# A change to a kernel

A Trainium2 kernel in raw Bass. Each change is traced through the code before it is run; then its result is given, and at the end why.

## The inputs

From the reference program:

~~~python
kernel_name = 'mk_sandwich_d1_jaxref_r8_4b8934'
~~~

The reference program's inputs, by name, type and shape:

~~~text
L0_attn_x: float32 [16, 512, 128]
L0_attn_W_qkv: float32 [384, 128]
L0_attn_conv_w: float32 [384, 1, 4]
L0_attn_W_z: float32 [128, 128]
L0_attn_W_b: float32 [16, 128]
L0_attn_W_a: float32 [16, 128]
L0_attn_dt_bias: float32 [16]
L0_attn_A_log: float32 [16]
L0_attn_W_out: float32 [128, 128]
L0_ffn_norm_scale: float32 [128]
L0_ffn_gate_w: float32 [128, 8]
L0_ffn_gate_b: float32 [8]
L0_ffn_mlp1_w: float32 [8, 128, 512]
L0_ffn_mlp1_b: float32 [8, 512]
L0_ffn_mlp2_w: float32 [8, 256, 128]
L0_ffn_mlp2_b: float32 [8, 128]
~~~

## The kernel

This version passes the check below. Parts that the changes do not touch are left out, as marked.

~~~python
from contextlib import ExitStack
import concourse.bass as bass
from concourse import mybir
F32 = mybir.dt.float32
F16 = mybir.dt.float16
BF16 = mybir.dt.bfloat16
I32 = mybir.dt.int32
ALU = mybir.AluOpType
ACT = mybir.ActivationFunctionType
AX = mybir.AxisListType
P = 128
EPS_LN = 1e-5
# ... lines 13 to 19 left out
def build_program(nc, x, W_qkv, conv_w, W_z, W_b, W_a, dt_bias, A_log, W_out,
                  norm_scale, gate_w, gate_b, mlp1_w, mlp1_b, mlp2_w, mlp2_b, out):
    NB, T, D = x.shape
    H = W_a.shape[0]
    HD = D // H
    K = conv_w.shape[2]
    E = mlp1_w.shape[0]
    HID = mlp2_w.shape[1]
    C = T // P
    N = NB * T
    NT = N // P
    TOP = 2
    W = P + 2
    REGION = N + P
    TILES = (TOP * N + E * (P - 1)) // P + 1
# ... lines 35 to 38 left out
    results = nc.dram_tensor("expert_results", [TOP * N, P], F32, kind="Internal").ap()
# ... lines 40 to 42 left out
    with ExitStack() as ctx:
        def sb(name, shape, dt=F32):
            return ctx.enter_context(nc.sbuf_tensor(name, shape, dt))
        def sem(name):
            return ctx.enter_context(nc.semaphore(name))
        def sems(names):
            return {n: sem(n) for n in names.split()}
        bank = [ctx.enter_context(nc.psum_tensor(f"bank{i}", [P, 512], F32)) for i in range(8)]
        B_T, B_P0, B_P1, B_N, B_B0, B_B1, B_O, B_W = bank
        X = sb("X", [P, NT, P])
# ... lines 53 to 96 left out
        def fence(eng, semaphore, n):
            if isinstance(n, int) and n <= 0:
                return
            eng.wait_ge(semaphore, n)
            eng.sem_inc(passed, 1)
        def after(eng, semaphore, n):
            if isinstance(n, int) and n <= 0:
                return
            eng.wait_ge(semaphore, n)
        with ExitStack() as stage:
            def st(name, shape, dt=F32):
                return stage.enter_context(nc.sbuf_tensor(name, shape, dt))
# ... lines 109 to 124 left out
            with nc.Block() as blk:
                @blk.sync
                def _(sp):
# ... lines 128 to 141 left out
                    for to, of in loads:
                        sp.dma_start(to, of).then_inc(s["w_in"], 16)
                    for q in range(4):
                        a, b = q * NT // 4, (q + 1) * NT // 4
                        sp.dma_start(X[:, a:b, :], xv[:, a:b, :]).then_inc(s["x_in"], 16)
                    sp.wait_ge(s["setup_dve"], 3)
                    sp.dma_start(b1p[1:2], b1l[:]).then_inc(s["bias_row"], 16)
                    sp.dma_start(b2p[1:2], b2l[:]).then_inc(s["bias_row"], 16)
                    sp.wait_ge(s["const_pool"], 2)
                    for n in range(SPARE):
                        a = E * REGION + n * P
                        sp.dma_start(rows[a:a + P, :], pad[:]).then_inc(s["bias_row"], 16)
                    sp.wait_ge(s["bias_row"], 16 * (2 + SPARE))
                    sp.wait_ge(s["w_in"], 16 * len(loads))
                    sp.wait_ge(s["x_in"], 64)
# ... lines 157 to 159 left out
                    def step(ins):
                        nonlocal n
                        n += 1
                        ins.then_inc(s["wstage"], 1)
# ... lines 164 to 206 left out
                def _(dve):
# ... lines 208 to 212 left out
                    dve.tensor_scalar(w1[:], w1[:], ns[:, 0:1], None, ALU.mult).then_inc(s["setup_dve"], 1)
# ... lines 214 to 216 left out
                    for h in range(2):
                        last = dve.tensor_copy(b1p[0:1, :, h * HID:(h + 1) * HID],
                                               b1[:, :, h:512:2])
                    last.then_inc(s["setup_dve"], 1)
                    dve.wait_ge(s["setup_dve"], 2)
                    dve.tensor_tensor(b2l[:], b2[:], b2p[0:1], ALU.subtract)
                    for h in range(2):
                        last = dve.tensor_tensor(b1l[:, :, h * HID:(h + 1) * HID], b1[:, :, h:512:2],
                                                 b1p[0:1, :, h * HID:(h + 1) * HID], ALU.subtract)
                    last.then_inc(s["setup_dve"], 1)
# ... lines 227 to 237 left out
                def _(act):
                    act.preload_act_table_set("natural_log_exp_and_others")
                    act.wait_ge(s["setup_dve"], 1)
                    for h in range(2):
                        act.activation(w1hi[:, :, h * HID:(h + 1) * HID], w1[:, :, h:512:2],
                                       ACT.Copy).then_inc(s["setup_act"], 1)
                    act.activation(w2hi[:], w2[:], ACT.Copy).then_inc(s["setup_act"], 1)
                    for j in range(K):
                        act.wait_ge(s["setup_pe"], j + 1)
                        act.activation(wchi[:, j], bank[j][:, 0:3 * P], ACT.Copy).then_inc(s["setup_act"], 1)
                    act.wait_ge(s["setup_pe"], K + 1)
                    act.activation(wphi[:], bank[4][:, 0:3 * P], ACT.Copy).then_inc(s["setup_act"], 1)
                    act.wait_ge(s["setup_pe"], K + 2)
                    act.activation(woT[:], bank[5][:, 0:P], ACT.Copy)
                    act.activation(hb[:], bank[5][:, P:P + 2], ACT.Copy).then_inc(s["setup_act"], 1)
# ... lines 253 to 255 left out
                    act.activation(negA[:], negA[:], ACT.Copy, scale=-1.0).then_inc(s["setup_act"], 1)
                @blk.tensor
                def _(pe):
                    pe.wait_ge(s["const_pool"], 3)
                    pe.wait_ge(s["setup_dve"], 1)
                    for j in range(K):
                        for g in range(3):
                            last = pe.transpose(bank[j][:, g * P:(g + 1) * P], wt[:, j, g, :], ident[:])
                        last.then_inc(s["setup_pe"], 1)
# ... lines 265 to 267 left out
                    pe.transpose(bank[4][:, 2 * P:3 * P], wz[:], ident[:]).then_inc(s["setup_pe"], 1)
# ... lines 269 to 271 left out
        with ExitStack() as stage:
            def st(name, shape, dt=F32):
                return stage.enter_context(nc.sbuf_tensor(name, shape, dt))
# ... lines 275 to 277 left out
            U = st("U", [P, C, P])
# ... lines 279 to 312 left out
            def F_dve_a(dve, n, p, b):
# ... lines 314 to 316 left out
                for c in range(C):
                    dve.bn_stats(stats[:, c, :], X[:, bass.ds(b * C + c, 1), :]).then_inc(s["f_stats"], 1)
# ... lines 319 to 321 left out
            def F_dve_b(dve, n, p, b):
                dve.wait_ge(s["f_rstd"], n)
                after(dve, s["f_uT"], n - 1)
                for c in range(C):
                    last = dve.tensor_scalar(U[:, c, :], X[:, bass.ds(b * C + c, 1), :], mv1[:, c, 0:1],
                                             rs1[:, c:c + 1], ALU.subtract, ALU.mult)
                last.then_inc(s["f_u"], 1)
            def F_dve_c(dve, n, p):
                dve.wait_ge(s["f_xhi"], n)
                after(dve, s["f_pz"], n - 2)
                dve.tensor_tensor(xlo[:, p, K - 1:], B_T[:], xhi[:, p, K - 1:], ALU.subtract).then_inc(s["f_xlo"], 1)
            def F_dve_v(dve, n, p):
                dve.wait_ge(s["f_sv"], n)
                dve.tensor_tensor(vs[:], B_P0[:], sg[0][:], ALU.mult).then_inc(s["f_vs"], 1)
                dve.wait_ge(s["f_vs"], n)
                dve.wait_ge(s["f_beta"], 2 * n)
                dve.tensor_tensor(vb[:], vs[:], beta[:], ALU.mult).then_inc(s["f_vb"], 1)
            def F_dve_k(dve, n, p):
                dve.wait_ge(s["f_sk"], n)
                dve.tensor_tensor(ks[:], B_P1[:], sg[1][:], ALU.mult).then_inc(s["f_ks"], 1)
            def F_dve_q(dve, n, p):
                dve.wait_ge(s["f_sq"], n)
                dve.tensor_tensor(qs[:], B_P0[:], sg[2][:], ALU.mult).then_inc(s["f_qs"], 1)
                dve.wait_ge(s["f_vhi"], n)
                dve.tensor_tensor(vlo[:, p], vb[:], vhi[:, p], ALU.subtract).then_inc(s["f_vlo"], 1)
            def F_dve_z(dve, n, p):
                dve.wait_ge(s["f_sz"], n)
                dve.tensor_tensor(zs[:, p], B_P1[:], sg[3][:], ALU.mult).then_inc(s["f_zs"], 1)
            def F_dve_kn(dve, n, p):
                dve.wait_ge(s["f_rk"], n)
                dve.tensor_tensor(kn[:, p], ks[:], rk[:], ALU.mult).then_inc(s["f_kn"], 1)
            def F_dve_qn(dve, n, p):
                dve.wait_ge(s["f_rq"], n)
                after(dve, s_qs, (n - 2) * HD)
                dve.tensor_tensor(qn[:, p], qs[:], rq[:], ALU.mult).then_inc(s["f_qn"], 1)
            def F_act(act, n, p):
# ... lines 358 to 361 left out
                act.activation(rs1[:], rs1[:], ACT.Exp, scale=-0.5).then_inc(s["f_rstd"], 1)
            def F_act_x(act, n, p):
                act.wait_ge(s["f_uT"], n)
                after(act, s["f_pz"], n - 2)
                act.activation(xhi[:, p, K - 1:], B_T[:], ACT.Copy).then_inc(s["f_xhi"], 1)
            def F_act_b(act, n, p):
# ... lines 368 to 372 left out
                act.activation(beta[:], B_P1[:], ACT.Exp, scale=-1.0).then_inc(s["f_eb"], 1)
# ... lines 374 to 378 left out
                act.activation(dec[:, p], dec[:, p], ACT.Exp, scale=negA[:, 0:1]).then_inc(s["f_dec"], 1)
                act.wait_ge(s["f_beta"], 2 * n - 1)
                act.activation(beta[:], beta[:], ACT.Exp, scale=-1.0).then_inc(s["f_beta"], 1)
            def sigmoid(act, n, ready, src, used, link, done, to):
                act.wait_ge(ready, n)
                after(act, used, n - 1)
                act.activation(to[:], src[:], ACT.Exp, scale=-1.0).then_inc(link, 1)
# ... lines 386 to 388 left out
                act.activation(to[:], to[:], ACT.Exp, scale=-1.0).then_inc(done, 1)
# ... lines 390 to 393 left out
            def F_act_q(act, n, p):
                act.wait_ge(s["f_vb"], n)
                after(act, s_bc[1], (n - 2) * (HD // 2))
                act.activation(vhi[:, p], vb[:], ACT.Copy).then_inc(s["f_vhi"], 1)
# ... lines 398 to 403 left out
            def F_act_nk(act, n, p):
# ... lines 405 to 411 left out
                act.activation(rk[:], rk[:], ACT.Exp, scale=-0.5).then_inc(s["f_rk"], 1)
            def F_act_nq(act, n, p):
# ... lines 414 to 417 left out
                act.activation(rq[:], rq[:], ACT.Exp, scale=-0.5, bias=epsc[:, 2:3]).then_inc(s["f_rq"], 1)
            def F_pe_a(pe, n, p):
                pe.wait_ge(s["f_u"], n)
                after(pe, s["e_slot"], n - 4)
                for c in range(C):
                    last = pe.transpose(B_T[:, c * P:(c + 1) * P], U[:, c, :], ident[:])
                last.then_inc(s["f_uT"], 1)
# ... lines 425 to 428 left out
            now = slice(K - 1, K - 1 + T)
# ... lines 430 to 438 left out
            def conv(pe, p, to, g, done):
                for j in range(K):
                    last = project(pe, to[:], wchi[:, j, g], wclo[:, j, g], xhi[:, p, j:j + T],
                                   xlo[:, p, j:j + T], j == 0, j == K - 1)
                last.then_inc(done, 1)
# ... lines 444 to 487 left out
            def S_dve(dve, n, p, v):
                base = (n - 1) * HD
                def product(v):
                    dve.wait_ge(s_bc[v % 2], (n - 1) * (HD // 2) + v // 2 + 1)
                    after(dve, s_scan, base + v - 1)
                    dve.tensor_tensor(kv[:, v % 2], BC[v % 2][:], kn[:, p], ALU.mult).then_inc(s_kv, 1)
# ... lines 494 to 502 left out
                dve.tensor_tensor_scan(Sv[:, v % 2], dec[:, p], kv[:, v % 2], 0.0,
                                       ALU.mult, ALU.add).then_inc(s_scan, 1)
            def S_pool(pool, n, p, v):
# ... lines 506 to 510 left out
                pool.tensor_tensor(qS[:, v % 2], Sv[:, v % 2], qn[:, p], ALU.mult).then_inc(s_qs, 1)
# ... lines 512 to 515 left out
            def E_act_r(act, n, p):
# ... lines 517 to 520 left out
                act.activation(ro[:], ro[:], ACT.Exp, scale=-0.5).then_inc(s["e_ro"], 1)
            def E_pe_a(pe, n, p):
                pe.wait_ge(s["e_o2"], n)
                pe.wait_ge(s["f_lq"], min(n + 1, NB) if isinstance(n, int) else n + 1)
                pe.matmul(B_N[:], blockms[:].rearrange("p a b -> p (a b)"), osq[:],
                          start=True, stop=True).then_inc(s["e_no"], 1)
            def E_dve_a(dve, n, p):
# ... lines 528 to 530 left out
                dve.tensor_tensor(og[:], B_O[:], ro[:], ALU.mult).then_inc(s["e_og"], 1)
                dve.wait_ge(s["e_og"], n)
                after(dve, s["e_wo"], n - 1)
                dve.tensor_tensor(gz[:], og[:], zs[:, p], ALU.mult).then_inc(s["e_gz"], 1)
            def E_pe_b(pe, n, p):
                pe.wait_ge(s["e_gz"], n)
                after(pe, s["e_y"], n - 1)
                for c in range(C):
                    last = pe.matmul(B_W[:, c * P:(c + 1) * P], gz[:, c * P:(c + 1) * P], woT[:],
                                     start=True, stop=True)
                last.then_inc(s["e_wo"], 1)
# ... lines 542 to 549 left out
            def E_act_b(act, n, p):
# ... lines 551 to 554 left out
                act.activation(rs2[:], rs2[:], ACT.Exp, scale=-0.5).then_inc(s["e_rs2"], 1)
            def E_dve_c(dve, n, p):
                dve.wait_ge(s["e_rs2"], 2 * n)
                after(dve, s["e_x1"], n - 1)
                for c in range(C):
                    last = dve.tensor_scalar(yn[:, c, :], B_W[:, c * P:(c + 1) * P], mv2[:, c, 0:1],
                                             rs2[:, c:c + 1], ALU.subtract, ALU.mult)
                last.then_inc(s["e_y"], 1)
            def E_pool_a(pool, n, p, b):
                pool.wait_ge(s["e_y"], n)
                at = X[:, bass.ds(b * C, C), :]
                pool.tensor_tensor(at, at, yn[:], ALU.add).then_inc(s["e_x1"], 1)
            def E_dve_d(dve, n, p, b):
                dve.wait_ge(s["e_x1"], n)
                for c in range(C):
                    dve.bn_stats(st3[:, c, :], X[:, bass.ds(b * C + c, 1), :]).then_inc(s["e_st3"], 1)
# ... lines 571 to 574 left out
            def E_act_c(act, n, p, b):
# ... lines 576 to 579 left out
                act.activation(rs3[:], rs3[:], ACT.Exp, scale=-0.5).then_inc(s["e_rs3"], 1)
            def E_act_rr(act, n, p):
# ... lines 582 to 585 left out
                act.activation(rr[:], rr[:], ACT.Exp, scale=-0.5).then_inc(s["e_rr"], 1)
            def E_dve_e(dve, n, p, b):
# ... lines 588 to 591 left out
                dve.tensor_tensor(ms[:], rs3[:], rs3[:], ALU.mult).then_inc(s["e_ms"], 1)
                dve.wait_ge(s["e_ms"], 2 * n - 1)
                dve.tensor_tensor(ms[:], ms[:], mv3[:, :, 1], ALU.mult).then_inc(s["e_ms"], 1)
            def E_dve_t(dve, n, p, b):
                dve.wait_ge(s["e_rr"], 2 * n)
                after(dve, s["e_t"], n - 1)
                dve.tensor_tensor(tsc[:], rr[:], rs3[:], ALU.mult).then_inc(s["e_tsc"], 1)
# ... lines 599 to 601 left out
                for c in range(C):
                    last = dve.tensor_scalar(tr[:, p, c, 0, 0:P], X[:, bass.ds(b * C + c, 1), :],
                                             mv3[:, c, 0:1], tsc[:, c:c + 1],
                                             ALU.subtract, ALU.mult)
                last.then_inc(s["e_t"], 1)
            def R_pe_t(pe, n, p):
                pe.wait_ge(s["e_t"], n)
                pe.wait_ge(s["f_xlo"], min(n + 3, NB) if isinstance(n, int) else n + 3)
                for c in range(C):
                    last = pe.transpose(B_T[:, c * P:(c + 1) * P], tr[:, p, c, 0, 0:P], ident[:])
                last.then_inc(s["e_tT"], 1)
            def R_pe_lg(pe, n, p):
                pe.wait_ge(s["e_tTs"], n)
                for c in range(C):
                    last = pe.matmul(B_T[:, c * E:(c + 1) * E], tTs[:, c * P:(c + 1) * P], gw[:],
                                     start=True, stop=True)
                last.then_inc(s["e_lg"], 1)
            def R_act_t(act, n, p):
                act.wait_ge(s["e_tT"], n)
                after(act, s["e_lg"], n - 1)
                act.activation(tTs[:], B_T[:], ACT.Copy).then_inc(s["e_tTs"], 1)
            def E_act_t2(act, n, p):
                act.wait_ge(s["e_t"], n)
                after(act, s_sent[p], sent(n, p))
                act.activation(tr[:, p, :, 1, 0:P], tr[:, p, :, 0, 0:P], ACT.Copy).then_inc(s["e_t2"], 1)
# ... lines 627 to 632 left out
            def R_dve(dve, n, p, part):
                link = [(0, 8, 12)[part]]
                def then(ins):
                    link[0] += 1
                    ins.then_inc(r_chain, 1)
                    dve.wait_ge(r_chain, (n - 1) * NR + link[0])
                if part == 0:
# ... lines 640 to 651 left out
                    dve.tensor_tensor(pd[:], m2[:], m1[:], ALU.subtract).then_inc(s["e_pd"], 1)
                if part == 1:
# ... lines 654 to 657 left out
                    dve.tensor_tensor(mask[:], one1[:], one2[:], ALU.add).then_inc(s["e_mask"], 1)
                if part == 2:
# ... lines 660 to 668 left out
                    then(dve.tensor_tensor(place[:], B_T[:, 64:64 + C * E].rearrange("p (c e) -> p c e", e=E),
                                           count[:].unsqueeze(1).to_broadcast([P, C, E]), ALU.add))
                    dve.tensor_tensor(count[:], count[:], B_T[:, 128:128 + E], ALU.add).then_inc(s["e_slot"], 1)
                    dve.tensor_tensor(one1[:], one1[:], place[:], ALU.mult)
                    then(dve.tensor_tensor(one2[:], one2[:], place[:], ALU.mult))
                    dve.tensor_reduce(slotf[:, :, 0], one1[:], AX.X, ALU.add)
                    then(dve.tensor_reduce(slotf[:, :, 1], one2[:], AX.X, ALU.add))
                    dve.tensor_copy(slot[:, p], slotf[:]).then_inc(s["e_meta"], 1)
                    assert link[0] == NR, link[0]
            def R_pe_pos(pe, n, p):
                pe.wait_ge(s["e_mask"], n)
                flat = mask[:].rearrange("p c e -> p (c e)")
                at = B_T[:, 64:64 + C * E]
                pe.matmul(at, tri[:], flat, start=True, stop=True, skip_group_check=True)
                for c in range(1, C):
                    pe.matmul(at[:, c * E:], ones_b[:], flat[:, 0:(C - c) * E],
                              start=False, stop=True, skip_group_check=True)
                for c in range(C):
                    last = pe.matmul(B_T[:, 128:128 + E], ones_b[:], mask[:, c], start=False, stop=True,
                                     skip_group_check=True)
                last.then_inc(s["e_pos"], 1)
            def R_pool(pool, n, p, some):
                pool.wait_ge(s["e_meta"], n)
                fence(pool, s["e_t2"], n)
                for i in some:
                    for c, k in ((i // TOP, i % TOP),):
                        pool.indirect_dma_start(
                            rows, bass.IndirectOffsetOnAxis(ap=slot[:, p, c, k:k + 1], axis=0),
                            tr[:, p, c, k, :], None).then_inc(s_sent[p], 16)
            def iterations(eng, step):
                for k in range(-2, 3):
                    step(k, stages(k), k % 2)
                with eng.Fori(1, NB // 2 - 2) as i:
# ... lines 702 to 709 left out
            with nc.Block() as blk:
                @blk.vector
                def _(dve):
                    for i, value in enumerate((EPS_LN, EPS_L2, -0.5 * 2.0794415416798357)):
                        dve.memset(epsc[:, i:i + 1], value)
                    dve.tensor_tensor(count[:], count[:], region0[:], ALU.add)
# ... lines 716 to 765 left out
                    def step(k, on, par):
                        a, b, e, r = k + 3, k + 2, k, k - 1
                        if "E" in on:
                            E_act_a(act, e, 1 - par)
                            E_act_r(act, e, 1 - par)
                        if "R" in on:
                            R_act_t(act, r, par)
                        if "B" in on:
                            F_act_b(act, b, 1 - par)
                            F_act_v(act, b, 1 - par)
                        if "A" in on:
                            F_act(act, a, par)
                        if "E" in on:
                            E_act_b(act, e, 1 - par)
                        if "R" in on:
                            R_act_p(act, r, par)
                        if "B" in on:
                            F_act_k(act, b, 1 - par)
                        if "E" in on:
                            E_act_c(act, e, 1 - par, k - 1)
                        if "B" in on:
                            F_act_q(act, b, 1 - par)
                        if "E" in on:
                            E_act_rr(act, e, 1 - par)
                        if "B" in on:
                            F_act_z(act, b, 1 - par)
                        if "A" in on:
                            F_act_x(act, a, par)
                        if "B" in on:
                            F_act_nk(act, b, 1 - par)
                            F_act_nq(act, b, 1 - par)
                        if "E" in on:
                            E_act_t2(act, e, 1 - par)
# ... lines 799 to 802 left out
                    def step(k, on, par):
                        a, b, c, e, r = k + 3, k + 2, k + 1, k, k - 1
                        if "S" in on:
                            S_pe(pe, c, par, -1)
                        for v in range(HD):
                            if "E" in on:
                                if v == 0:
                                    E_pe_a(pe, e, 1 - par)
                                if v == 2:
                                    E_pe_b(pe, e, 1 - par)
                            if "R" in on:
                                if v == 0:
                                    R_pe_t(pe, r, par)
                                if v == 1:
                                    R_pe_lg(pe, r, par)
                                if v == 4:
                                    R_pe_pos(pe, r, par)
                            if "S" in on:
                                S_pe(pe, c, par, v)
                            if "B" in on:
                                if v == 0:
                                    F_pe_ab(pe, b, 1 - par)
                                if v == 1:
                                    F_pe_v(pe, b, 1 - par)
                                if v == 2:
                                    F_pe_k(pe, b, 1 - par)
                                if v == 3:
                                    F_pe_q(pe, b, 1 - par)
                                if v == 5:
                                    F_pe_z(pe, b, 1 - par)
                                if v == 6:
                                    F_pe_nk(pe, b, 1 - par)
                                if v == 7:
                                    F_pe_nq(pe, b, 1 - par)
                            if "A" in on:
                                if v == 5:
                                    F_pe_a(pe, a, par)
                    iterations(pe, step)
                @blk.gpsimd
                def _(pool):
                    def step(k, on, par):
                        c, e, r = k + 1, k, k - 1
                        for v in range(HD):
                            if "S" in on:
                                S_pool(pool, c, par, v)
                            if "E" in on and v == 3:
                                E_pool_a(pool, e, 1 - par, k - 1)
                            if "R" in on:
                                if v >= 5:
                                    R_pool(pool, r, par, ((0, 1, 2), (3, 4, 5), (6, 7))[v - 5])
# ... lines 853 to 859 stand in the diff
            cnt, tiles_of, ends, one = (st(n, [P, E]) for n in ("cnt", "tiles_of", "ends", "one"))
            jt = st("jt", [P, E, NT])
            over = st("over", [P, E, NT])
            tj = st("tj", [P, TILES, E])
            le = st("le", [P, TILES, E])
            te, first, tnum, start = (st(n, [P, TILES]) for n in ("te", "first", "tnum", "start"))
            pnum = st("pnum", [P, 1])
            padrow = st("padrow", [P, W])
            padat = st("padat", [P, E], I32)
            t_const, t_chain, t_pad = sem("t_const"), sem("t_chain"), sem("t_pad")
            with nc.Block() as blk:
                @blk.gpsimd
                def _(pool):
                    pool.iota(jt[:], pattern=[[0, E], [P, NT]], base=0, channel_multiplier=0,
                              allow_small_or_imprecise_dtypes=True).then_inc(t_const, 1)
                    pool.iota(tj[:], pattern=[[1, TILES], [0, E]], base=0, channel_multiplier=0,
                              allow_small_or_imprecise_dtypes=True).then_inc(t_const, 1)
                    pool.iota(tnum[:], pattern=[[1, TILES]], base=0, channel_multiplier=0,
# ... lines 878 to 885 left out
                    for e in range(E):
                        pool.indirect_dma_start(
                            rows, bass.IndirectOffsetOnAxis(ap=padat[:, e:e + 1], axis=0),
# ... lines 889 to 891 left out
                def _(dve):
                    link = [0]
                    def then(ins):
                        link[0] += 1
                        ins.then_inc(t_chain, 1)
                        dve.wait_ge(t_chain, link[0])
                    dve.wait_ge(t_const, 6)
                    then(dve.tensor_scalar(padat[:], count[:], pnum[:, 0:1], None, ALU.add))
                    then(dve.tensor_tensor(cnt[:], count[:], region0[:], ALU.subtract))
                    then(dve.tensor_tensor(over[:], cnt[:].unsqueeze(2).to_broadcast([P, E, NT]), jt[:], ALU.is_gt))
                    then(dve.tensor_reduce(tiles_of[:], over[:], AX.X, ALU.add))
                    then(dve.tensor_tensor_scan(ends[:], one[:], tiles_of[:], 0.0, ALU.mult, ALU.add))
                    ends_b = ends[:].unsqueeze(1).to_broadcast([P, TILES, E])
                    then(dve.tensor_tensor(le[:], ends_b, tj[:], ALU.is_le))
                    then(dve.tensor_reduce(te[:], le[:], AX.X, ALU.add))
                    then(dve.tensor_tensor(le[:], le[:], ends_b, ALU.mult))
                    then(dve.tensor_reduce(first[:], le[:], AX.X, ALU.max))
# ... lines 909 to 916 stand in the diff
            RING = 4
            G = st("G", [P, RING, W])
            thi, tlo = st("thi", [P, 2, P], F16), st("tlo", [P, 2, P], F16)
# ... lines 920 to 954 stand in the diff
                        load(j, j)
                    with sp.Fori(1, TILES // 4) as r:
                        for i in range(4):
# ... lines 958 to 974 stand in the diff
                        bias = b1p[:, bass.ds(e, 1), :].rearrange("p a f -> p (a f)")
                        pe.matmul(to, ones16[:], bias, start=True, stop=False)
# ... lines 977 to 995 stand in the diff
                            w_lo = w2lo[:, bass.ds(e, 1), c, :].rearrange("p a f -> p (a f)")
                            pe.matmul(to, hi, w_hi, start=False, stop=False)
# ... lines 998 to 1093 stand in the diff
        with ExitStack() as stage:
            def st(name, shape, dt=F32):
                return stage.enter_context(nc.sbuf_tensor(name, shape, dt))
            Y = st("Y", [P, 2, TOP, C, P])
            U4, Z4, O4 = st("U4", [P, 2, C, P]), st("Z4", [P, 2, C, P]), st("O4", [P, 2, C, P])
            st4, mv4, rs4 = st("st4", [P, C, 6]), st("mv4", [P, C, 2]), st("rs4", [P, C])
            o = sems("o_sum o_u o_z o_st o_mv o_ln o_rs o_n o_x o_const")
            o_in, o_out = (sem("o_in0"), sem("o_in1")), (sem("o_out0"), sem("o_out1"))
            eps4 = st("eps4", [P, 1])
            def both(eng, step):
                step(0, 0)
                step(1, 1)
                with eng.Fori(1, NB // 2) as r:
                    for i in range(2):
                        step(2 * r + i, i)
            with nc.Block() as blk:
                @blk.sync
                def _(sp):
                    def step(b, p):
                        after(sp, o["o_z"], b - 1)
                        for k in range(TOP):
                            sp.dma_start(Y[:, p, k], rv[:, k, bass.ds(b * C, C), :]).then_inc(o_in[p], 16)
                    both(sp, step)
                @blk.gpsimd
                def _(pool):
                    def step(b, p):
                        pool.wait_ge(o_in[p], 16 * b - 16 * p + 32)
                        pool.tensor_tensor(Y[:, p, 0], Y[:, p, 0], Y[:, p, 1], ALU.add).then_inc(o["o_sum"], 1)
                    both(pool, step)
                @blk.vector
                def _(dve):
                    dve.memset(eps4[:], EPS_LN).then_inc(o["o_const"], 1)
                    def step(b, p):
                        n = b + 1
                        after(dve, o["o_z"], n - 2)
                        for c in range(C):
                            last = dve.tensor_scalar(U4[:, p, c], X[:, bass.ds(b * C + c, 1), :],
                                                     NORM3[:, bass.ds(b * C + c, 1), 0],
                                                     NORM3[:, bass.ds(b * C + c, 1), 1],
                                                     ALU.subtract, ALU.mult)
                        last.then_inc(o["o_u"], 1)
                        dve.wait_ge(o["o_u"], n)
                        dve.wait_ge(o["o_sum"], n)
                        after(dve, o["o_n"], n - 2)
                        dve.tensor_tensor(Z4[:, p], U4[:, p], Y[:, p, 0], ALU.add).then_inc(o["o_z"], 1)
                        dve.wait_ge(o["o_z"], n)
                        after(dve, o["o_mv"], n - 1)
                        for c in range(C):
                            last = dve.bn_stats(st4[:, c], Z4[:, p, c])
                        last.then_inc(o["o_st"], 1)
                        after(dve, o["o_ln"], n - 1)
                        after(dve, o["o_n"], n - 1)
                        fence(dve, o["o_st"], n)
                        for c in range(C):
                            last = dve.bn_aggr(mv4[:, c], st4[:, c])
                        last.then_inc(o["o_mv"], 1)
                        dve.wait_ge(o["o_rs"], n)
                        after(dve, o["o_x"], n - 2)
                        for c in range(C):
                            last = dve.tensor_scalar(U4[:, p, c], Z4[:, p, c], mv4[:, c, 0:1], rs4[:, c:c + 1],
                                                     ALU.subtract, ALU.mult)
                        last.then_inc(o["o_n"], 1)
                        dve.wait_ge(o["o_n"], n)
                        after(dve, o_out[p], 16 * (b - p) // 2 if isinstance(b, int) else 8 * b - 8 * p)
                        dve.tensor_tensor(O4[:, p], X[:, bass.ds(b * C, C), :], U4[:, p], ALU.add).then_inc(o["o_x"], 1)
                    both(dve, step)
                @blk.scalar
                def _(act):
                    act.wait_ge(o["o_const"], 1)
                    def step(b, p):
                        n = b + 1
                        act.wait_ge(o["o_mv"], n)
                        after(act, o["o_n"], n - 1)
                        act.activation(rs4[:], mv4[:, :, 1], ACT.Ln, bias=eps4[:, 0:1]).then_inc(o["o_ln"], 1)
                        act.wait_ge(o["o_ln"], n)
                        act.activation(rs4[:], rs4[:], ACT.Exp, scale=-0.5).then_inc(o["o_rs"], 1)
                        act.wait_ge(o["o_x"], n)
                        act.dma_start(ov[:, bass.ds(b * C, C), :], O4[:, p]).then_inc(o_out[p], 16)
# ... lines 1172 to 1177 left out
def kernel(**inputs):
# ... lines 1179 to 1192 left out
    return r.results[0]["out_0_dram"]
~~~

## The check

Each version is built for the chip and then run in the instruction-level simulator with its race detector on. The run must end, and the outputs must be finite and agree with the reference within bounds. A version can fail by a data race, a semaphore race, a deadlock, NaN or inf, wrong values, a read of memory that it has not written, or a refusal by the build. The simulator fills memory that was never written with NaN and refuses most reads of bytes that still belong to an earlier tile. The race detector takes semaphore waits and drains, with what follows from them, as order. Queue order serves between TensorE's matmuls and transposes, except in the row-tile case below; on another engine it does not order a compute instruction's write after an earlier compute instruction's read, whatever the distance. It also counts as data races, when nothing orders them, two engines on one PSUM bank and 32-partition quadrant, reads included; two matmuls from different row tiles of one tiling mode into one bank and quadrant; and two Pool instructions in which different Q7 cores both read or both write the same 16 partitions, the cores being counted from each operand's start partition. A wait on an engine's compute instruction covers its earlier compute instructions. Most reads of SBUF or PSUM bytes last written under another tensor's name are refused, padding included.

## Change 1, to the kernel above

~~~diff
--- before.py
+++ after.py
@@ -853,7 +853,7 @@
                     iterations(pool, step)
                     for p in range(2):
                         pool.wait_ge(s_sent[p], 16 * C * TOP * NB // 2)
-        tab = sb("tab", [P, TILES, 2], I32)
+        tab = sb("tab", [P, 2, TILES], I32)
         with ExitStack() as stage:
             def st(name, shape, dt=F32):
                 return stage.enter_context(nc.sbuf_tensor(name, shape, dt))
@@ -909,8 +909,8 @@
                     then(dve.tensor_tensor(first[:], tnum[:], first[:], ALU.subtract))
                     then(dve.tensor_scalar(first[:], first[:], float(P), None, ALU.mult))
                     then(dve.tensor_scalar(start[:], te[:], float(REGION), None, ALU.mult))
-                    then(dve.tensor_tensor(tab[:, :, 0], start[:], first[:], ALU.add))
-                    then(dve.tensor_scalar(tab[:, :, 1], te[:], float(E - 1), None, ALU.min))
+                    then(dve.tensor_tensor(tab[:, 0, :], start[:], first[:], ALU.add))
+                    then(dve.tensor_scalar(tab[:, 1, :], te[:], float(E - 1), None, ALU.min))
         with ExitStack() as stage:
             def st(name, shape, dt=F32):
                 return stage.enter_context(nc.sbuf_tensor(name, shape, dt))
@@ -920,35 +920,35 @@
             gate, lin, sig, hid = (st(n, [P, 2, HID]) for n in ("gate", "lin", "sig", "hid"))
             hhi, hlo = st("hhi", [P, 2, 2 * P], F16), st("hlo", [P, 2, 2 * P], F16)
             yw = st("yw", [P, RING, P])
-            where = st("where", [P, RING], I32)
+            where, wgt = st("where", [P, RING], I32), st("wgt", [P, RING])
             m = sems("m_in0 m_in1 m_in2 m_in3 m_T m_hi m_lo m_h m_gate m_lin m_e1 m_e2 m_sig m_gs m_hid "
                      "m_hT m_hhi m_hlo m_y m_yw m_where m_out0 m_out1 m_out2 m_out3")
             m_in = (m["m_in0"], m["m_in1"], m["m_in2"], m["m_in3"])
             m_out = (m["m_out0"], m["m_out1"], m["m_out2"], m["m_out3"])
             B_H, B_HT, B_Y = (bank[1], bank[2]), (bank[3], bank[4]), (bank[5], bank[6])
-            def tiles(eng, step):
-                step(-1, True, False, False, 3)
-                step(0, True, True, False, 0)
-                for k in range(1, 4):
-                    step(k, True, True, True, k)
-                with eng.Fori(1, TILES // 4 - 1) as r:
+            def tiles(eng, step, begin=lambda k: None):
+                def single(k):
+                    if k % 4 == 0:
+                        begin(k)
+                    step(k, k % 4, k + 1 < TILES, 0 <= k < TILES, 0 < k <= TILES, k > 1)
+                for k in range(-1, 8):
+                    single(k)
+                with eng.Fori(2, TILES // 4 - 1) as r:
+                    begin(4 * r)
                     for i in range(4):
-                        step(4 * r + i, True, True, True, i)
-                for k in range(TILES - 4, TILES - 1):
-                    step(k, True, True, True, k % 4)
-                step(TILES - 1, False, True, True, 3)
-                step(TILES, False, False, True, 0)
-            def filled(n, q):
-                return 4 * (n - 1 - q) + 16
+                        step(4 * r + i, i, True, True, True, True)
+                for k in range(TILES - 4, TILES + 2):
+                    single(k)
+            def filled(t, q):
+                return 4 * (t - q) + 16
             with nc.Block() as blk:
                 @blk.sync
                 def _(sp):
-                    def load(j, q):
-                        if not (isinstance(j, int) and j < RING):
-                            sp.wait_ge(m["m_T"], j - RING + 1)
-                            sp.wait_ge(m["m_yw"], j - RING + 1)
-                            sp.wait_ge(m["m_where"], j - RING + 1)
-                        at = sp.value_load(tab[0:1, bass.ds(j, 1), 0:1], min_val=0,
+                    def load(t, q):
+                        if not (isinstance(t, int) and t < RING):
+                            sp.wait_ge(m["m_T"], t - RING + 1)
+                            sp.wait_ge(m["m_where"], t - RING + 1)
+                        at = sp.value_load(tab[0:1, 0, bass.ds(t, 1)], min_val=0,
                                            max_val=E * REGION + (SPARE - 1) * P)
                         sp.dma_start(G[:, q, :], rows[bass.ds(at, P), :]).then_inc(m_in[q], 16)
                     for j in range(4):
@@ -958,17 +958,19 @@
                             load(4 * r + i, i)
                 @blk.tensor
                 def _(pe):
-                    def transposes(n, q):
-                        p = q % 2
-                        pe.wait_ge(m_in[q], filled(n, q))
-                        after(pe, m["m_lo"], n - 1)
+                    experts = {}
+                    def begin(k):
+                        for i in range(-2, 4):
+                            if not isinstance(k, int) or 0 <= k + i < TILES:
+                                experts[i] = pe.value_load(tab[0:1, 1, bass.ds(k + i, 1)], min_val=0, max_val=E - 1)
+                    def transposes(t, q):
+                        pe.wait_ge(m_in[q], filled(t, q))
+                        after(pe, m["m_lo"], t)
                         pe.transpose(bank[0][:, 0:P], G[:, q, 0:P], ident[:]).then_inc(m["m_T"], 1)
-                    def first_product(n, q):
-                        p = q % 2
-                        e = pe.value_load(tab[0:1, bass.ds(n - 1, 1), 1:2], min_val=0, max_val=E - 1)
-                        pe.wait_ge(m["m_lo"], n)
-                        pe.wait_ge(m["m_hi"], n)
-                        after(pe, m["m_lin"], n - 2)
+                    def first_product(t, p, e):
+                        pe.wait_ge(m["m_lo"], t + 1)
+                        pe.wait_ge(m["m_hi"], t + 1)
+                        after(pe, m["m_lin"], t - 1)
                         to = B_H[p][:]
                         w_hi = w1hi[:, bass.ds(e, 1), :].rearrange("p a f -> p (a f)")
                         w_lo = w1lo[:, bass.ds(e, 1), :].rearrange("p a f -> p (a f)")
@@ -977,19 +979,18 @@
                         pe.matmul(to, thi[:, p], w_hi, start=False, stop=False)
                         pe.matmul(to, thi[:, p], w_lo, start=False, stop=False)
                         pe.matmul(to, tlo[:, p], w_hi, start=False, stop=True).then_inc(m["m_h"], 1)
-                    def second_product(n, q):
-                        p = q % 2
-                        e = pe.value_load(tab[0:1, bass.ds(n - 1, 1), 1:2], min_val=0, max_val=E - 1)
-                        pe.wait_ge(m["m_hid"], n)
-                        after(pe, m["m_hlo"], n - 2)
+                    def hidden_transposes(t, p):
+                        pe.wait_ge(m["m_hid"], t + 1)
+                        after(pe, m["m_hlo"], t - 1)
                         pe.transpose(B_HT[p][:, 0:P], hid[:, p, 0:P], ident[:])
                         pe.transpose(B_HT[p][:, P:2 * P], hid[:, p, P:2 * P], ident[:]).then_inc(m["m_hT"], 1)
+                    def second_product(t, p, e):
                         to = B_Y[p][:, 0:P]
-                        after(pe, m["m_yw"], n - 2)
+                        after(pe, m["m_yw"], t - 1)
                         pe.matmul(to, ones16[:], b2p[:, bass.ds(e, 1), :].rearrange("p a f -> p (a f)"),
                                   start=True, stop=False)
-                        pe.wait_ge(m["m_hhi"], n)
-                        pe.wait_ge(m["m_hlo"], n)
+                        pe.wait_ge(m["m_hhi"], t + 1)
+                        pe.wait_ge(m["m_hlo"], t + 1)
                         for c in range(2):
                             hi, lo = hhi[:, p, c * P:(c + 1) * P], hlo[:, p, c * P:(c + 1) * P]
                             w_hi = w2hi[:, bass.ds(e, 1), c, :].rearrange("p a f -> p (a f)")
@@ -998,96 +999,93 @@
                             pe.matmul(to, hi, w_lo, start=False, stop=False)
                             last = pe.matmul(to, lo, w_hi, start=False, stop=c == 1)
                         last.then_inc(m["m_y"], 1)
-                    def step(k, a, b, c, q):
-                        if a:
-                            transposes(k + 2, (q + 1) % 4)
-                        if b:
-                            first_product(k + 1, q)
-                        if c:
-                            second_product(k, (q + 3) % 4)
-                    tiles(pe, step)
+                    def step(k, q, ahead, now, behind, last):
+                        if last:
+                            hidden_transposes(k - 2, q % 2)
+                        if now:
+                            first_product(k, q % 2, experts[q])
+                        if ahead:
+                            transposes(k + 1, (q + 1) % 4)
+                        if last:
+                            second_product(k - 2, q % 2, experts[q - 2])
+                    tiles(pe, step, begin)
                 @blk.vector
                 def _(dve):
-                    def step(k, a, b, c, q):
+                    def step(k, q, ahead, now, behind, last):
                         p = q % 2
-                        if b:
-                            n = k + 1
-                            dve.wait_ge(m["m_h"], n)
-                            after(dve, m["m_gs"], n - 2)
+                        if last:
+                            dve.wait_ge(m["m_hhi"], k - 1)
+                            after(dve, m["m_y"], k - 3)
+                            dve.tensor_tensor(hlo[:, p], B_HT[p][:, 0:HID], hhi[:, p],
+                                              ALU.subtract).then_inc(m["m_hlo"], 1)
+                        if behind:
+                            dve.wait_ge(m["m_gs"], k)
+                            dve.wait_ge(m["m_lin"], k)
+                            after(dve, m["m_hT"], k - 2)
+                            dve.scalar_tensor_tensor(hid[:, 1 - p], lin[:, 1 - p], 1.0, sig[:, 1 - p], ALU.add,
+                                                     ALU.mult).then_inc(m["m_hid"], 1)
+                        if now:
+                            dve.wait_ge(m["m_h"], k + 1)
+                            after(dve, m["m_gs"], k - 1)
                             dve.tensor_scalar(gate[:, p], B_H[p][:, 0:HID], LIMIT, GUARD, ALU.min,
                                               ALU.max).then_inc(m["m_gate"], 1)
-                            after(dve, m["m_hid"], n - 2)
+                            after(dve, m["m_hid"], k - 1)
                             dve.tensor_scalar(lin[:, p], B_H[p][:, HID:], LIMIT, -LIMIT, ALU.min,
                                               ALU.max).then_inc(m["m_lin"], 1)
-                        if c:
-                            n = k
-                            dve.wait_ge(m["m_hhi"], n)
-                            dve.tensor_tensor(hlo[:, 1 - p], B_HT[1 - p][:, 0:HID], hhi[:, 1 - p],
-                                              ALU.subtract).then_inc(m["m_hlo"], 1)
-                        if a:
-                            n = k + 2
-                            dve.wait_ge(m["m_hi"], n)
-                            after(dve, m["m_h"], n - 2)
+                        if ahead:
+                            dve.wait_ge(m["m_hi"], k + 2)
+                            after(dve, m["m_h"], k)
                             dve.tensor_tensor(tlo[:, 1 - p], bank[0][:, 0:P], thi[:, 1 - p],
                                               ALU.subtract).then_inc(m["m_lo"], 1)
-                        if b:
-                            n = k + 1
-                            dve.wait_ge(m["m_gs"], n)
-                            dve.wait_ge(m["m_lin"], n)
-                            after(dve, m["m_hT"], n - 2)
-                            dve.scalar_tensor_tensor(hid[:, p], lin[:, p], 1.0, sig[:, p], ALU.add,
-                                                     ALU.mult).then_inc(m["m_hid"], 1)
                     tiles(dve, step)
                 @blk.scalar
                 def _(act):
-                    def step(k, a, b, c, q):
+                    def step(k, q, ahead, now, behind, last):
                         p = q % 2
-                        n = k + 1
-                        if b:
-                            act.wait_ge(m["m_gate"], n)
-                            after(act, m["m_hid"], n - 2)
+                        if last:
+                            act.wait_ge(m["m_hT"], k - 1)
+                            after(act, m["m_y"], k - 3)
+                            act.activation(hhi[:, p], B_HT[p][:, 0:HID], ACT.Copy).then_inc(m["m_hhi"], 1)
+                        if ahead:
+                            act.wait_ge(m["m_T"], k + 2)
+                            after(act, m["m_h"], k)
+                            act.activation(thi[:, 1 - p], bank[0][:, 0:P], ACT.Copy).then_inc(m["m_hi"], 1)
+                        if now:
+                            act.wait_ge(m["m_gate"], k + 1)
+                            after(act, m["m_hid"], k - 1)
                             act.activation(sig[:, p], gate[:, p], ACT.Exp, scale=-ALPHA).then_inc(m["m_e1"], 1)
-                        if a:
-                            act.wait_ge(m["m_T"], n + 1)
-                            after(act, m["m_h"], n - 1)
-                            act.activation(thi[:, 1 - p], bank[0][:, 0:P], ACT.Copy).then_inc(m["m_hi"], 1)
-                        if b:
-                            act.wait_ge(m["m_e1"], n)
+                            act.wait_ge(m["m_e1"], k + 1)
                             act.activation(sig[:, p], sig[:, p], ACT.Ln, bias=1.0).then_inc(m["m_e2"], 1)
-                        if c:
-                            act.wait_ge(m["m_hT"], n - 1)
-                            after(act, m["m_y"], n - 3)
-                            act.activation(hhi[:, 1 - p], B_HT[1 - p][:, 0:HID], ACT.Copy).then_inc(m["m_hhi"], 1)
-                        if b:
-                            act.wait_ge(m["m_e2"], n)
+                            act.wait_ge(m["m_e2"], k + 1)
                             act.activation(sig[:, p], sig[:, p], ACT.Exp, scale=-1.0).then_inc(m["m_sig"], 1)
-                        if c:
-                            act.wait_ge(m["m_y"], n - 1)
-                            qc = (q + 3) % 4
-                            if not (isinstance(k, int) and k <= RING):
-                                act.wait_ge(m_out[qc], filled(k, qc) - 16)
-                            act.activation(yw[:, qc], B_Y[1 - p][:, 0:P], ACT.Copy,
-                                           scale=G[:, qc, P:P + 1]).then_inc(m["m_yw"], 1)
+                        if last:
+                            t, qt = k - 2, (q + 2) % 4
+                            act.wait_ge(m["m_where"], k - 1)
+                            act.wait_ge(m["m_y"], k - 1)
+                            if not (isinstance(k, int) and t < RING):
+                                act.wait_ge(m_out[qt], filled(t, qt) - 16)
+                            act.activation(yw[:, qt], B_Y[p][:, 0:P], ACT.Copy,
+                                           scale=wgt[:, qt:qt + 1]).then_inc(m["m_yw"], 1)
                     tiles(act, step)
                 @blk.gpsimd
                 def _(pool):
-                    def step(k, a, b, c, q):
+                    def step(k, q, ahead, now, behind, last):
                         p = q % 2
-                        if b:
-                            n = k + 1
-                            pool.wait_ge(m["m_sig"], n)
+                        if now:
+                            pool.wait_ge(m["m_sig"], k + 1)
                             pool.tensor_tensor(sig[:, p], gate[:, p], sig[:, p], ALU.mult).then_inc(m["m_gs"], 1)
-                            fence(pool, m_in[q], filled(n, q))
-                            fence(pool, m_out[q], filled(n, q) - 16)
+                            fence(pool, m_in[q], filled(k, q))
+                            fence(pool, m_out[q], filled(k, q) - 16)
+                            pool.tensor_copy(wgt[:, q:q + 1], G[:, q, P:P + 1])
                             pool.tensor_copy(where[:, q:q + 1], G[:, q, P + 1:W]).then_inc(m["m_where"], 1)
-                        if c:
-                            qc = (q + 3) % 4
-                            pool.wait_ge(m["m_yw"], k)
-                            fence(pool, m["m_where"], k)
+                        if last:
+                            qt = (q + 2) % 4
+                            pool.wait_ge(m["m_yw"], k - 1)
+                            fence(pool, m["m_where"], k - 1)
                             pool.indirect_dma_start(
-                                results, bass.IndirectOffsetOnAxis(ap=where[:, qc:qc + 1], axis=0),
-                                yw[:, qc], None, bounds_check=TOP * N - 1,
-                                oob_is_err=False).then_inc(m_out[qc], 16)
+                                results, bass.IndirectOffsetOnAxis(ap=where[:, qt:qt + 1], axis=0),
+                                yw[:, qt], None, bounds_check=TOP * N - 1,
+                                oob_is_err=False).then_inc(m_out[qt], 16)
                     tiles(pool, step)
                     for q in range(4):
                         pool.wait_ge(m_out[q], 16 * (TILES // RING))
~~~

### Trace

**Step 1. Hunks in order.**
- `tab` goes from `[P, TILES, 2]` to `[P, 2, TILES]`, with the same bytes. Its two DVE writers become `tab[:, 0, :]` and `tab[:, 1, :]`.
- A new SBUF tensor `wgt [P, RING]` appears beside `where`.
- `tiles` gets a new schedule with `begin`, `single`, and flags `ahead/now/behind/last`. `filled` is re-based to tile number t.
- SP `load` drops the `m_yw` wait and has a new `tab` index.
- PE: six expert registers are loaded by `begin`. The second product is split into `hidden_transposes` and `second_product`, both two tiles late.
- DVE, ACT and Pool are reordered. The `yw` scale comes from `wgt`, which Pool copies out of `G`.

**Step 2. `tab` and registers.** `start`, `first` and `te` are `[P, TILES]`, matching `tab[:, 0, :]` and `tab[:, 1, :]`. Each row is fully written in the earlier block. SP reads `tab[0:1, 0, ds(t,1)]` (start row), and PE reads `tab[0:1, 1, ...]` (expert). The halves agree, and no left-out line is known to use `tab` otherwise.

**Step 3. Loop coverage.** Take TILES = 72 as an example. `single` runs k = -1..7, the `Fori(2, 17)` covers k = 8..67, and `single` covers 68..73. The old body also started at `4 * r` and resumed at TILES-4, so the end is exclusive.
- k=-1: only `ahead`, tile 0 in slot 0.
- k=0, 1: `now`, with `behind` from k=1.
- k=2: `last`, t=0.
- k=71: `ahead` is false.
- k=72: `behind` (tile 71) and `last` (70).
- k=73: `last` (71) alone.

Each stage serves each tile once.

**Step 4. Does `experts` hold the right tile?** k=0 loads i=0..3. k=2 uses `experts[q - 2]` = `experts[0]`, tile 0; k=3 uses tile 1. k=4 loads -2..3, so `experts[-2]` is tile 2. The loop loads all six at each `begin(4 * r)`, with lowest index 4·2-2 = 6. k=68 reloads, and k=72 loads only -2 and -1, tiles 70 and 71, used at k=72 (q=0) and k=73 (q=1). No stale key is used. Value loads in the text number 4+6+6+6+2 = 24; the old text had 4+3 before the loop, 8 in it and 9 after, also 24. More are live together (six), and the allocator's limit is not printed.

**Step 5. PE against PSUM readers.**
- Bank 0: `transposes(k+1)` waits `m_lo` ≥ k+1, so tile k's `tlo` is done. That instruction itself waited for `m_hi`, so ACT's read is done too. `tlo(k+1)` waits `m_hi` ≥ k+2, so ACT and DVE never read together.
- `B_H[p]`: product k waits `m_lin` ≥ k-1, tile k-2. The `gate` read is earlier on DVE, and the wait covers it.
- `B_HT[p]`: tile t waits `m_hlo` ≥ t-1, tile t-2, and that `hlo` waited for `hhi`. DVE's read comes after `m_hhi`.
- `B_Y[p]`: waits `m_yw` ≥ t-1, tile t-2's only reader.

The bias matmul still starts each group in its own bank, and the hidden transposes use another bank. The PSUM page's rule about two open groups is not touched.

**Step 6. Double-buffered SBUF.**
- `thi/tlo[1-p]` for tile k+1 wait `m_h` ≥ k, tile k-1. That product waited for `m_lo`, so DVE's own read of `thi` is covered.
- `hhi` and `hlo` for t=k-2 wait `m_y` ≥ k-3, tile k-4, whose product waited for `m_hlo`.
- `hid[1-p]` for tile k-1 waits `m_hT` ≥ k-2, tile k-3.
- `gate(k)` waits `m_gs` ≥ k-1; Pool's multiply had waited for `m_sig`, so ACT's read is in as well.
- `lin(k)` and `sig(k)` wait `m_hid` ≥ k-1, tile k-2, which read both.
- `hid(k-1)` itself waits `m_gs` ≥ k and `m_lin` ≥ k.

All counts agree.

**Step 7. Is `G` overwritten early now that `m_yw` is gone from `load`?** `G` is read by the transpose (`m_T`) and Pool's two copies. `load(t)` waits `m_T` and `m_where` ≥ t-3, i.e. tile t-4. The `wgt` copy has no increment, but it precedes the `where` copy on Pool, and the check says a wait on a compute instruction covers earlier compute instructions. ACT no longer reads `G`. The removed wait has no remaining reader to protect.

**Step 8. `wgt`, `where`, `yw`.** Pool writes `wgt[:, q]` at tile k after `fence(pool, m_out[q], filled(k, q) - 16)`. For k=4, q=0 that is 16, the scatter of tile 0, issued at Pool step 2 after `m_yw` ≥ 1. So ACT has read `wgt[:, 0]`. For k=0..3 the value is 0 and `fence` returns. ACT waits `m_where` ≥ k-1 before reading tile k-2's `wgt`, so it is written first. The old slot's `yw`: k=6, t=4, qt=0, wait 16; in the loop at r=2, i=0, t=6, qt=2, wait 4·(6-2) = 16, the scatter of tile 2. A slot has one scatter in flight, so no other increment meets the wait. `wgt[:, qt:qt+1]` is a `[P,1]` fp32 scale, which ScalarE takes as a pointer operand. Pool touches only SBUF, both copies start at partition 0, and same cores serve same partitions.

**Step 9. Deadlock: a middle trip, k=10.**
- PE: hidden(8) needs `hid(8)`, DVE step 9. `hid(8)` needs `gs(8)`, Pool step 8, from `sig(8)`, ACT step 8.
- PE product 10 needs `tlo(10)`, the end of DVE step 9. Then transpose 11 needs the load of tile 11, which needs `m_T` ≥ 8 and `m_where` ≥ 8, tile 7. Pool step 7 needs only the scatter of tile 3, issued at step 5.
- ACT `hhi(8)` follows hidden(8); `thi(11)` follows transpose 11.
- DVE: `hlo(8)` follows `hhi(8)`; `hid(9)` needs `gs(9)`, from ACT step 9; `gate(10)` follows product 10; `tlo(11)` follows `thi(11)`.
- ACT `sig(10)` follows `gate(10)`, then `yw(8)` needs PE's second product 8, needing `hhi(8)`, `hlo(8)` and `m_yw` ≥ 7, from ACT step 9.
- Pool: `gs(10)`, copies, scatter 8 after `yw(8)`.

Every arrow goes to an earlier step or an earlier position, with no cycle.

**Step 10. Ends.** At k=-1 the waits `m_lo` ≥ 0 and `m_h` ≥ -1 are skipped by `after`. At k=2, `m_y` ≥ -1 is skipped. At k=72, hid(71) needs `gs` = 72, given at Pool step 71. At k=73 PE finds hid(71), and Pool scatters 71. Each slot then totals 16·18, matching the closing wait `16 * (TILES // RING)`.

**Step 11. Values.** Parity of k-2 equals parity of k, so `hhi[:, p]`, `B_HT[p]`, `B_Y[p]` belong to tile k-2. `behind` uses 1-p, tile k-1. The arithmetic is the same; the weight is the same column of the same row.

**Step 12. Weighing.** No fault was found. The riskiest new access is ACT's read of `wgt`, closed ahead by `act.wait_ge(m["m_where"], k - 1)` and behind by Pool's `m_out` fence. What remains open is register pressure from six live experts, with an unprinted limit. The forecast is a pass.

Verdict before the run: it passes the check (chance of passing: 88 in 100).

### Result

The version passed the check.

## Why change 1 passed

A near version failed with a data race:

~~~text
RaceCondition: Single-core race (core 0)
READ(wgt) without proper synchronization with prior op WRITE(wgt) which is Pool instruction #875, but this READ is only synchronized with Pool instructions through #874.
Prior Instruction I-6859 :  PL TensorCopy out=[dt.float32@wgt_set+2:[[4, 128], [1, 1]]] in=[dt.float32@G_set+388:[[520, 128], [1, 1]]] 
Current Instruction I-6645 : ACT Activation wait:S[m_out2]>=528 out=[dt.float32@yw_set+256:[[512, 128], [1, 128]]] in=[dt.float32@bank5_set:[[512, 128], [1, 128]], 0, dt.float32@wgt_set+2:[[4, 128], [1, 1]], 0] func=ActivationFunctionType.Copy  update:S[m_yw]++1
~~~

From that version to this one:

~~~diff
--- before.py
+++ after.py
@@ -1061,4 +1061,5 @@
                         if last:
                             t, qt = k - 2, (q + 2) % 4
+                            act.wait_ge(m["m_where"], k - 1)
                             act.wait_ge(m["m_y"], k - 1)
                             if not (isinstance(k, int) and t < RING):
~~~

The place most easily broken is the new path of the routing weight. Pool writes `pool.tensor_copy(wgt[:, q:q + 1], G[:, q, P:P + 1])`, and ACT reads it two tiles later as `scale=wgt[:, qt:qt + 1]`. The line that holds it is `act.wait_ge(m["m_where"], k - 1)`: the increment sits on the `where` copy just after the `wgt` copy, and by the stated check a wait on an engine's compute instruction covers its earlier compute instructions.

The near version lacks only that line. Its message names the pair: Pool TensorCopy #875 writing `wgt_set+2` from `G_set+388` (2·130+128, slot 2), and the ACT Activation writing `yw_set+256`. The wait `S[m_out2]>=528` gives 4·(t-2)=528, so t=134; it concerns the scatter of tile 130, issued before the copy for 134. The `m_y` chain goes back through `m_hid` to `m_gs`, whose multiply precedes the copy; that this chain is what reaches #874 is likely.

Before the change ACT read `G[:, qc, P:P + 1]` directly, and `m_y` led back through the transpose to `pe.wait_ge(m_in[q], ...)`, so the load was ordered.

Reuse of a `wgt` slot is held already by Pool's own `pool.wait_ge(m["m_yw"], k - 1)` before the old tile's scatter, two Pool steps earlier; `fence(pool, m_out[q], filled(k, q) - 16)`, which waits for that scatter, comes after it and repeats the order for `wgt`. A run without that fence: not run.

On a chip. No chip run of this version is shown, and a pass in the simulator leaves that open.

The trace in hindsight. Step 8 decided it, with step 7's point that the `where` increment covers the preceding `wgt` copy; the near run confirms that wait is needed.

Step 9 is false twice, harmlessly. "`m_yw` ≥ 7, from ACT step 9": the seventh increment is tile 6, ACT step 8. "Pool step 7 needs only the scatter of tile 3": its copies also follow `m_sig` ≥ 8 and `m_in[3]` ≥ 32. Both extra needs lie at earlier positions, so no cycle appears.

Step 3's exclusive `Fori` end and step 4's register limit were not printed; the pass settles both for this build. Step 2 rested on left-out lines for other uses of `tab`.

To carry over. When a per-partition scale moves from a DMA-filled buffer to a copy made by another engine, check that the reader waits on an increment on that copy or on a later compute instruction or drain of that engine, not merely on a chain ending at an earlier instruction of that engine.
